# A change to a kernel

A Trainium2 kernel in raw Bass. Each change is traced through the code before it is run; then its result is given, and at the end why.

## The inputs

The reference program's inputs, by name, type and shape:

~~~text
L0_attn_hidden_states: float32 [1, 1024, 512]
L0_attn_Wq_a: float32 [512, 192]
L0_attn_q_a_ln_w: float32 [192]
L0_attn_Wq_b: float32 [192, 6144]
L0_attn_Wkv_a: float32 [512, 128]
L0_attn_kv_a_ln_w: float32 [64]
L0_attn_Wkv_b: float32 [64, 8192]
L0_attn_Wo: float32 [4096, 512]
L0_ffn_weight: float32 [512, 512]
L0_ffn_bias: float32 [512]
L0_ffn_lora_A: float32 [3, 16, 512]
L0_ffn_lora_B: float32 [3, 512, 16]
L0_ffn_lora_start_indices: int32 [4]
L1_attn_wq: float32 [512, 512]
L1_attn_bq: float32 [512]
L1_attn_wk: float32 [512, 128]
L1_attn_bk: float32 [128]
L1_attn_wv: float32 [512, 128]
L1_attn_bv: float32 [128]
L1_ffn_weight: float32 [512, 512]
L2_attn_w_q: float32 [512, 512]
L2_attn_w_k: float32 [512, 512]
L2_attn_w_v: float32 [512, 512]
L2_attn_w_o: float32 [512, 512]
L2_ffn_gate_w: float32 [1376, 512]
L2_ffn_up_w: float32 [1376, 512]
L2_ffn_down_w: float32 [512, 1376]
L2_ffn_gate_scale: float32 []
L2_ffn_up_scale: float32 []
L2_ffn_down_scale: float32 []
L3_attn_w_down: float32 [128, 512]
L3_attn_b_down: float32 [128]
L3_attn_w_up: float32 [512, 128]
L3_attn_b_up: float32 [512]
L3_attn_gate1: float32 []
L3_attn_hy_in_w: float32 [552, 128]
L3_attn_hy_conv_w: float32 [288, 1, 7]
L3_attn_hy_conv_b: float32 [288]
L3_attn_hy_dt_bias: float32 [4]
L3_attn_hy_A_log: float32 [4]
L3_attn_hy_D: float32 [4]
L3_attn_hy_fcD_w: float32 [4, 256]
L3_attn_hy_norm_w: float32 [256]
L3_attn_hy_out_w: float32 [128, 256]
L3_ffn_gate_w: float32 [8, 512]
L3_ffn_base_w: float32 [512, 512]
L3_ffn_base_b: float32 [512]
L3_ffn_lora_A: float32 [8, 16, 512]
L3_ffn_lora_B: float32 [8, 512, 16]
~~~

## The kernel

This version passes the check below. Parts that the changes do not touch are left out, as marked.

~~~python
from contextlib import ExitStack
import numpy as np
import concourse.bass as bass
from concourse import mybir
P = 128
T = 1024
NT = T // P
D = 512
KC = D // P
LN_EPS = 1e-5
ALU = mybir.AluOpType
ACT = mybir.ActivationFunctionType
# ... lines 13 to 19 left out
class Chip:
    def __init__(self, nc, ctx, consts):
# ... lines 22 to 26 left out
        self.ident = self.sb("ident", [P, P])
# ... lines 28 to 37 left out
        self.ps = ctx.enter_context(nc.psum_tensor("ps", [P, 8, 512], F32))
# ... lines 39 to 66 left out
def start(chip, x_dram):
# ... lines 68 to 70 left out
    with nc.Block() as block:
        @block.sync
        def _(sp):
# ... lines 74 to 76 left out
            sp.dma_start(chip.ident[:], chip.consts["ident"]).then_inc(s_load, 16)
# ... lines 78 to 82 left out
class Norms:
    def __init__(self, chip, residual, last, rows=None, src=None, turn_bank=None):
        self.chip, self.residual, self.last = chip, residual, last
# ... lines 86 to 90 left out
        self.order = [at for step in self.steps for at in step]
# ... lines 92 to 94 left out
        chip.spent(ln_stats=4 * N, ln_prepared=2 * N, ln_pow=N, ln_ready=N,
                   ln_moved=NT // 2 if residual else 0, ln_summed=NT if residual else 0, ln_scaled=NT,
                   ln_turned=0 if last else NT, ln_copied=0 if last else NT)
    def count(self, kind, at, each):
        return self.base[kind] + each * (self.order.index(at) + 1)
    def wait_tile(self, engine, kind, t):
        engine.wait_ge(self.chip.sem("ln_" + kind), self.base[kind] + t + 1)
    def statistics(self, dve, n, p):
        chip, nc = self.chip, self.chip.nc
# ... lines 104 to 115 left out
        pair = slice(2 * p, 2 * p + 2)
        nc.vector.tensor_scalar(chip.prepared[:, n, 1, pair], chip.moments[:, n, pair, 1], LN_EPS, None,
                                ALU.add).then_inc(s_prepared, 1)
        nc.vector.tensor_scalar(chip.prepared[:, n, 0, pair], chip.moments[:, n, pair, 0], -1.0, None,
                                ALU.mult).then_inc(s_prepared, 1)
    def add_scaled(self, dve, p):
        chip, nc = self.chip, self.chip.nc
# ... lines 123 to 133 left out
        chip, nc = self.chip, self.chip.nc
# ... lines 135 to 141 left out
    def gpsimd(self, pool):
        chip, nc = self.chip, self.chip.nc
        s_prepared, s_pow, s_ready, s_moved = (chip.sem("ln_" + n) for n in ("prepared", "pow", "ready", "moved"))
        moved = self.base["moved"]
        for n, p in self.order:
            pair = slice(2 * p, 2 * p + 2)
            pool.wait_ge(s_prepared, self.count("prepared", (n, p), 2) - 1)
            nc.gpsimd.tensor_tensor(chip.applied[:, n, 0, pair], chip.prepared[:, n, 1, pair],
# ... lines 150 to 152 left out
            if n:
                nc.gpsimd.tensor_tensor(chip.applied[:, n, 1, pair], chip.prepared[:, n, 0, pair],
                                        chip.applied[:, n, 0, pair], ALU.mult).then_inc(s_ready, 1)
                continue
            if self.last:
                nc.gpsimd.tensor_tensor(chip.spare[:], chip.prepared[:, n, 0, pair], chip.applied[:, n, 0, pair],
                                        ALU.mult).then_inc(s_moved, 1)
                pool.wait_ge(s_moved, moved + 1)
                nc.gpsimd.tensor_tensor(chip.applied[:, n, 1, pair], chip.spare[:], chip.offsets[:, pair],
                                        ALU.add).then_inc(s_ready, 1)
                pool.wait_ge(s_ready, self.count("ready", (n, p), 1))
            else:
                nc.gpsimd.tensor_tensor(chip.spare[:], chip.prepared[:, n, 0, pair], chip.applied[:, n, 0, pair],
                                        ALU.mult).then_inc(s_ready, 1)
                pool.wait_ge(s_ready, self.count("ready", (n, p), 1))
                nc.gpsimd.tensor_tensor(chip.offsets[:, pair], chip.offsets[:, pair], chip.spare[:],
# ... lines 169 to 172 left out
        chip, nc = self.chip, self.chip.nc
# ... lines 174 to 186 left out
        chip = self.chip
# ... lines 188 to 190 left out
    def tensor(self, pe):
        if self.last:
            return
        chip, nc = self.chip, self.chip.nc
        for t in range(NT):
            self.wait_tile(pe, "scaled", t)
            for c in range(KC):
                mm = nc.tensor.transpose(chip.ps[:, self.turn_bank(t), c * P:(c + 1) * P],
                                         chip.f[:, t, c * P:(c + 1) * P], chip.ident[:])
# ... lines 200 to 203 left out
        chip = self.chip
# ... lines 205 to 211 left out
    chip.normed = True
    return Norms(chip, True, chip.last, rows, src, turn_bank)
def renorm(chip, add_f, loads=None):
    if chip.normed:
        chip.normed = False
# ... lines 217 to 239 left out
        self.chip, self.name, self.mem = chip, name, ExitStack()
        self.side = chip.side
        chip.side = "right" if chip.side == "left" else "left"
# ... lines 243 to 247 left out
    def load(self, sp, dst, src):
        sp.dma_start(dst, src).then_inc(self.sem, 16)
# ... lines 250 to 270 left out
    nc, ps, yT = chip.nc, chip.ps, chip.yT
# ... lines 272 to 341 left out
def l1_ffn(chip, add_f):
    nc, ps, yT = chip.nc, chip.ps, chip.yT
# ... lines 344 to 348 left out
    with ExitStack() as mem:
# ... lines 350 to 357 left out
        with nc.Block() as block:
# ... lines 359 to 398 left out
            def _(pe):
                for o in range(KC):
                    pe.wait_ge(s_b, 2 + 6 * (o + 1))
                    for c in range(KC):
                        mm = nc.tensor.transpose(ps[:, o, c * P:(c + 1) * P], pos[:, o, c * P:(c + 1) * P],
                                                 chip.ident[:])
# ... lines 405 to 414 left out
def l2_ffn_weights(chip, a):
# ... lines 416 to 423 left out
    def loads(sp):
        for i, name in enumerate(("gs", "us", "ds")):
            sp.dma_start(w.sc[:, i:i + 1], a["l2f_" + name].partition_broadcast(P)).then_inc(w.s_s, 16)
        for i in range(3):
            cols = slice(w.cuts[i], w.cuts[i + 1])
            sp.dma_start(w.g[:, :, cols], weights_view(a["l2f_g"])[:, :, cols]).then_inc(w.s_w[i], 16)
            sp.dma_start(w.u[:, :, cols], weights_view(a["l2f_u"])[:, :, cols]).then_inc(w.s_w[i], 16)
# ... lines 431 to 434 left out
def l2_ffn(chip, add_f):
    nc, ps, yT = chip.nc, chip.ps, chip.yT
# ... lines 437 to 445 left out
    with ExitStack() as mem:
# ... lines 447 to 452 left out
        with nc.Block() as block:
            @block.tensor
            def _(pe):
                for n, (m, h) in enumerate(jobs):
                    M = P if m < FULL else REST
# ... lines 458 to 469 left out
                for t in range(NT):
                    if t >= 2:
                        pe.wait_ge(s_f, b_f + t - 1)
                    for m in range(NM):
                        M = P if m < FULL else REST
# ... lines 475 to 479 left out
            def _(act):
                act.wait_ge(s_s, 48)
                for n, (m, h) in enumerate(jobs):
                    M = P if m < FULL else REST
# ... lines 484 to 490 left out
            def _(dve):
                dve.wait_ge(s_s, 48)
                for n, (m, h) in enumerate(jobs):
                    M = P if m < FULL else REST
# ... lines 495 to 542 left out
def l3_attn(chip, add_f):
    nc, ps, yT = chip.nc, chip.ps, chip.yT
# ... lines 545 to 551 left out
    with ExitStack() as mem:
# ... lines 553 to 607 left out
        chip.spent(l3a_pe_done=2, l3a_pool_done=NT)
        for r in range(2):
            src = mid if r == 0 else u
            bp, ba, bv, bo = (chip.base("l3a_" + n) for n in ("pe_done", "act_done", "dve_done", "pool_done"))
            with nc.Block() as block:
                @block.tensor
                def _(pe):
# ... lines 615 to 638 left out
                    for t in range(NT):
                        pe.wait_ge(s_act, ba + 13 + t)
                        mm = nc.tensor.transpose(ps[:, t // 4, (t % 4) * P:(t % 4 + 1) * P], urow[:, t, :],
                                                 chip.ident[:])
# ... lines 643 to 744 left out
def l3_ffn(chip, add_f):
    nc, ps, yT = chip.nc, chip.ps, chip.yT
# ... lines 747 to 752 left out
    with ExitStack() as mem:
# ... lines 754 to 767 left out
        with nc.Block() as block:
            @block.tensor
            def _(pe):
# ... lines 771 to 776 left out
                for t in range(NT):
                    pe.wait_ge(s_lw, t + 1)
                    mm = nc.tensor.transpose(ps[:, 4 + t // 4, (t % 4) * P:(t % 4 + 1) * P], low[:, t, :],
                                             chip.ident[:])
# ... lines 781 to 849 left out
GROUPS = HEADS // GROUP
HALVES = 2
SPAN = T // HALVES
UNITS = GROUPS * HALVES
QT = NT // HALVES
STEPS = NT * 2
# ... lines 856 to 858 left out
ST_BANKS = 3
# ... lines 860 to 862 left out
TURN_STEP = STEPS - AHEAD + 2
PV_STEP = [(2 * j + 4, 2 * j + 5) for j in range(6)] + [(16, 17), (17, 18)]
OUT_STEP, TURN_OUT_STEP = 19, 21
def rows_out(chip, name, w):
    nc, ps, f, yT = chip.nc, chip.ps, chip.f, chip.yT
    s_row, b_row = chip.shared("rows", NT)
    s_t, s_c = (chip.sem(name + n) for n in ("_out_turned", "_out_copied"))
    with ExitStack() as mem:
        following = chip.next_weights()
        norms = stage_norms(chip, (s_row, b_row), lambda t: ps[:, t, :], lambda t: t)
        with nc.Block() as block:
# ... lines 874 to 879 left out
            def _(pe):
                for t in range(NT):
                    for c in range(KC):
                        mm = nc.tensor.transpose(ps[:, t, c * P:(c + 1) * P], f[:, t, c * P:(c + 1) * P], chip.ident[:])
# ... lines 884 to 895 left out
                    nc.scalar.copy(yT[:, :, t * P:(t + 1) * P],
                                   ps[:, t, :].rearrange("p (c q) -> p c q", c=KC)).then_inc(s_c, 1)
                norms.scalar(act)
            @block.gpsimd
            def _(pool):
                norms.gpsimd(pool)
            @block.vector
            def _(dve):
                for k in range(len(norms.steps)):
                    norms.vector(dve, k)
                norms.vector_end(dve)
def small_attn_weights(chip, a, name, kv_heads, rope):
    NV = kv_heads * HD
    w = Weights(chip, name)
    w.wq, w.wk, w.wv = w.sb("wq", [P, KC, D]), w.sb("wk", [P, KC, NV]), w.sb("wv", [P, KC, NV])
    if rope:
        w.bv = w.sb("bv", [P, NV])
        w.cos, w.sin = w.sb("cos", [P, T]), w.sb("sin", [P, T])
        w.bq, w.bk = w.sb("bq", [P, 4]), w.sb("bk", [P, 2])
    else:
        w.wo = w.sb("wo", [P, KC, D])
    w.transfers(8 if rope else 4)
    def loads(sp):
        w.load(sp, w.wq[:], weights_view(a[name + "_wq"]))
        w.load(sp, w.wk[:], weights_view(a[name + "_wk"]))
        w.load(sp, w.wv[:], weights_view(a[name + "_wv"]))
        if rope:
            w.load(sp, w.cos[:], a[name + "_cos"])
            w.load(sp, w.sin[:], a[name + "_sin"])
            w.load(sp, w.bq[:], a[name + "_bq"])
            w.load(sp, w.bk[0:64, :], a[name + "_bk"])
            w.load(sp, w.bv[:], a[name + "_bv"].partition_broadcast(P))
        else:
            w.load(sp, w.wo[:], weights_view(a[name + "_wo"]))
    w.loads = loads
    return w
def small_attn(chip, add_f, name, kv_heads, rope):
    nc, ps, f, yT = chip.nc, chip.ps, chip.f, chip.yT
    SCALE = float(HD) ** -0.5
    OWN_KEYS = kv_heads == HEADS
    KP = 2 if OWN_KEYS else 1
    NV = kv_heads * HD
    NP = 2 if rope else 1
    w = chip.take_ahead()
    renorm(chip, add_f)
    q_dram = nc.dram_tensor(f"{name}_q_parts", (2 * HD, HEADS, T), F32).ap()
    k_dram = nc.dram_tensor(f"{name}_k_parts", (2 * HD, kv_heads, T), F32).ap()
    with ExitStack() as mem:
        def sb(n, shape, dt=F32):
            return mem.enter_context(nc.sbuf_tensor(f"{name}_{n}", shape, dt, side=w.side))
        vext = sb("vext", [P, NT, kv_heads, 2 * HD])
        high, low = sb("high", [P, 2, NP, SPAN], F32R), sb("low", [P, 2, NP, SPAN], F32R)
        q = sb("q", [P, SLOTS, 2, T], F32R)
        k = sb("k", [P, SLOTS, KP, T], F32R)
        q_bits, k_bits = q[:].bitcast(F32), k[:].bitcast(F32)
        prob = sb("prob", [P, 4, GROUP, SPAN])
        osb = sb("osb", [P, SPAN])
        mx = sb("mx", [P, 2, 2, 2, QT, 2])
        mcol = sb("mcol", [P, 4 * QT])
        mrow = sb("mrow", [4 * QT, P], F32R)
        rden = sb("rden", [P, 2, QT, GROUP])
        if rope:
            tmp, res, ab = sb("tmp", [P, 4, SPAN]), sb("res", [P, 2, 2, SPAN]), sb("ab", [P, 2, 2, SPAN])
            s_bias, s_rot, s_pt, s_vb = (chip.sem(f"{name}_{n}") for n in ("biased", "rotated", "pool_rotated", "v_biased"))
        def by_heads(rows):
            return rows.rearrange("e h t -> h e t")
        units = []
        if rope:
            units.append((w.wk, w.bk, [0, 64], [0, 1], 64, k_dram[:, :, :]))
            for g in range(2):
                units.append((w.wq, w.bq, [(2 * i + g) * P for i in range(2)], [2 * i + g for i in range(2)], P,
                              q_dram[:, 16 * g:16 * g + 16, :]))
        else:
            for m in range(4):
                units.append((w.wk, None, [m * P], [0], P, k_dram[:, 8 * m:8 * m + 8, :]))
                units.append((w.wq, None, [m * P], [0], P, q_dram[:, 8 * m:8 * m + 8, :]))
        NU = len(units)
        NJ = 2 * NU
        JOB_PIECES = KC * NP
        UNIT_PIECES = 2 * JOB_PIECES
# ... lines 976 to 985 stand in the diff
        s_low, b_low = chip.shared("sa_qk_low", NP * NJ)
        stores = [chip.shared(f"sa_qk_stored{i}", 32 * NP * (NJ // 2)) for i in range(2)]
        s_first, b_first = chip.shared("sa_first_loaded", 16 * 8)
        LOADS = 16 * 8
        loaded = [chip.shared(f"sa_heads_loaded{i}", LOADS * len(range(i, GROUPS, SLOTS)) - (LOADS // 2 if i == 0 else 0))
                  for i in range(SLOTS)]
        placed = [chip.shared(f"sa_max_placed{i}", 64 * (UNITS // 2)) for i in range(2)]
        s_v, b_v = chip.shared("sa_v", NT)
        s_vout, b_vout = chip.shared("sa_v_out", NT)
        s_one, b_one = chip.shared("sa_ones", 2)
        s_vone, b_vone = chip.shared("sa_v_ones", 1)
        s_mm, b_mm = chip.shared("sa_max_scores", UNITS * PAIRS_OF_MAX)
        s_red, b_red = chip.shared("sa_reduced", UNITS * PAIRS_OF_MAX)
        s_neg, b_neg = chip.shared("sa_negated", UNITS)
        s_mt, b_mt = chip.shared("sa_max_turned", UNITS)
        s_mrow, b_mrow = chip.shared("sa_max_rows", UNITS)
        s_st, b_st = chip.shared("sa_scores", UNITS * STEPS)
        s_exp, b_exp = chip.shared("sa_exps", 2 * UNITS * STEPS)
        s_pv, b_pv = chip.shared("sa_pv", UNITS * NT)
        s_oev, b_oev = chip.shared("sa_o_out", UNITS)
        s_ot, b_ot = chip.shared("sa_o_turned", UNITS)
        s_rd, b_rd = chip.shared("sa_recip", UNITS)
        s_out, b_out = chip.shared("sa_o_done", UNITS)
        O = ps[:, ST_BANKS, :]
        V_BANKS = (0, 1, 2, 3) if rope else (2, 3, 0, 1)
        following = chip.next_weights() if rope else None
        def proj_bank(u, i, h):
            if rope:
                return 4 * (u % 2) + 2 * i + h
            return 2 * (u if u < 3 else (u - 3) % 2) + h
        def proj(J, i):
            u, h = divmod(J, 2)
            return ps[0:units[u][4], proj_bank(u, i, h), :]
        def wait_stored(engine, J):
            if J >= 2:
                s, b = stores[J % 2]
                engine.wait_ge(s, b + 32 * NP * (J // 2))
        max_at, turn_at = {}, {}
        ring = []
        for at in range(-1, TOTAL):
            for m in range(BEFORE) if at < 0 else [at + BEFORE]:
                if m < UNITS * PAIRS_OF_MAX:
                    max_at.setdefault(at, []).append(m)
                    ring.append(("pair", m))
                if at == -1 and m == FIRST_TURN:
                    ring.append(("turn", 0))
            if at >= 0 and at % STEPS == TURN_STEP and at // STEPS + 1 < UNITS:
                turn_at[at // STEPS + 1] = at
                ring.append(("turn", at // STEPS + 1))
            if at >= TURN_OUT_STEP and (at - TURN_OUT_STEP) % STEPS == 0:
                ring.append(("out", (at - TURN_OUT_STEP) // STEPS))
        ring.append(("out", UNITS - 1))
        ring_of = {job: r for r, job in enumerate(ring)}
        def banks(job):
            first = ST_BANKS + 1 + 2 * (ring_of[job] % RING)
            return ps[:, first:first + 2, :]
        def st(at, hf):
            return ps[:, (2 * at + hf) % ST_BANKS, :]
        def wait_bank(engine, job):
            r = ring_of[job] - RING
            if r < 0:
                if rope:
                    engine.wait_ge(s_rot, 6 * 4)
                else:
                    engine.wait_ge(s_low, b_low + 6)
                return
            kind, n = ring[r]
            if kind == "pair":
                engine.wait_ge(s_red, b_red + n + 1)
            elif kind == "out":
                engine.wait_ge(s_out, b_out + n + 1)
            else:
                engine.wait_ge(s_mrow, b_mrow + n + 1)
        def place(m):
            u, i = divmod(m, PAIRS_OF_MAX)
            p, rest = divmod(i, QT * 2)
            return u, p, rest // 2, rest % 2
        def v_rows(t):
            return ps[:, V_BANKS[t % 4], 0:NV].rearrange("p (h e) -> p h e", e=HD)
        def step_of(at):
            u, s = divmod(at, STEPS)
            return u, s // 2, s % 2
        pv_at = {}
        for u in range(UNITS):
            for j in range(NT):
                for c in range(2):
                    pv_at.setdefault(min(u * STEPS + PV_STEP[j][c], TOTAL - 1), []).append((u, j, c))
        def unit_ended(at, lag):
# ... lines 1074 to 1080 stand in the diff
                def store(J):
                    u, h = divmod(J, 2)
                    M, rows = units[u][4], units[u][5]
                    E = HD // NP
                    for i in range(NP):
                        sp.wait_ge(s_high, b_high + NP * J + i + 1)
                        sp.dma_start(by_heads(rows[E * i:E * i + E, :, SPAN * h:SPAN * h + SPAN]),
                                     high[0:M, J % 2, i, :].bitcast(F32)).then_inc(stores[J % 2][0], 16)
                        sp.wait_ge(s_low, b_low + NP * J + i + 1)
                        sp.dma_start(by_heads(rows[HD + E * i:HD + E * i + E, :, SPAN * h:SPAN * h + SPAN]),
                                     low[0:M, J % 2, i, :].bitcast(F32)).then_inc(stores[J % 2][0], 16)
                def stored(J):
                    for i in range(2):
                        s, b = stores[i]
                        sp.wait_ge(s, b + 32 * NP * ((J + 2 - i) // 2))
                def load_q(g, s, cols):
                    slot = g % SLOTS
                    for hf in range(2):
                        heads = slice(g * GROUP + hf, (g + 1) * GROUP, 2)
                        sp.dma_start(q_bits[64 * hf:64 * hf + 2 * HD, slot, :, cols], q_dram[:, heads, cols]).then_inc(s, 16)
                        sp.dma_start(q_bits[64 * hf + 2 * HD:64 * hf + 3 * HD, slot, :, cols],
                                     q_dram[0:HD, heads, cols]).then_inc(s, 16)
                def load_k(g, s):
                    slot = g % SLOTS
                    for hf in range(2):
                        heads = slice(g * GROUP + hf, (g + 1) * GROUP, 2) if OWN_KEYS else slice(g, g + 1)
                        sp.dma_start(k_bits[64 * hf:64 * hf + HD, slot, :, :], k_dram[0:HD, heads, :]).then_inc(s, 16)
                        sp.dma_start(k_bits[64 * hf + HD:64 * hf + 3 * HD, slot, :, :], k_dram[:, heads, :]).then_inc(s, 16)
                def load(g):
                    load_k(g, loaded[g % SLOTS][0])
                    load_q(g, loaded[g % SLOTS][0], slice(0, T))
                def place_max(u):
                    sp.wait_ge(s_mrow, b_mrow + u + 1)
                    g, half = divmod(u, HALVES)
                    for hf in range(2):
                        row = 64 * hf + MAX_ROW
                        for p in range(2):
                            rows = slice(QT * (2 * hf + p), QT * (2 * hf + p) + QT)
                            sp.dma_start(q_bits[row:row + 1, g % SLOTS, p, SPAN * half:SPAN * half + SPAN],
                                         mrow[rows, :].bitcast(F32)).then_inc(placed[u % 2][0], 16)
                store(0)
                store(1)
                stored(1)
                sp.wait_ge(s_one, b_one + 2)
                load_k(0, s_first)
                store(2)
                stored(2)
                load_q(0, s_first, slice(0, SPAN))
                store(3)
                stored(3)
                load_q(0, loaded[0][0], slice(SPAN, T))
                load(1)
                if rope:
                    load(2)
                    store(4)
                    place_max(0)
                    store(5)
# ... lines 1138 to 1147 stand in the diff
                    if u == 1 and following:
                        following.loads(sp)
                    place_max(u)
                    g, half = divmod(u, HALVES)
                    if half == 1 and SLOTS <= g + SLOTS - 1 < GROUPS:
                        sp.wait_ge(s_st, b_st + g * HALVES * STEPS)
                        load(g + SLOTS - 1)
            @block.gpsimd
            def _(pool):
                for hf in range(2):
                    nc.gpsimd.memset(k_bits[64 * hf + 32:64 * hf + 64, :, :, :], 1.0).then_inc(s_one, 1)
                pool.wait_ge(s_one, b_one + 2)
                nc.gpsimd.memset(vext[:, :, :, HD:2 * HD], 1.0).then_inc(s_vone, 1)
                if not rope:
                    return
                w.wait(pool)
                pool.wait_ge(s_rot, 6 * DIRECT)
                for J in range(DIRECT, NJ):
                    h, par, r = J % 2, J % 2, 6 * (J - DIRECT)
                    cols = slice(SPAN * h, SPAN * h + SPAN)
                    pool.wait_ge(s_bias, 2 * (J - DIRECT) + 2)
                    nc.gpsimd.tensor_tensor(tmp[:, 0, :], ab[:, par, 0, :], w.cos[:, cols], ALU.mult).then_inc(s_pt, 1)
                    nc.gpsimd.tensor_tensor(tmp[:, 1, :], ab[:, par, 1, :], w.sin[:, cols], ALU.mult).then_inc(s_pt, 1)
                    nc.gpsimd.tensor_tensor(tmp[:, 2, :], ab[:, par, 0, :], w.sin[:, cols], ALU.mult).then_inc(s_pt, 1)
                    nc.gpsimd.tensor_tensor(tmp[:, 3, :], ab[:, par, 1, :], w.cos[:, cols], ALU.mult).then_inc(s_pt, 1)
                    pool.wait_ge(s_high, b_high + NP * (J - 1))
                    pool.wait_ge(s_low, b_low + NP * J)
                    pool.wait_ge(s_pt, r + 4)
                    nc.gpsimd.tensor_tensor(res[:, par, 0, :], tmp[:, 0, :], tmp[:, 1, :], ALU.subtract).then_inc(s_pt, 1)
                    nc.gpsimd.tensor_tensor(res[:, par, 1, :], tmp[:, 2, :], tmp[:, 3, :], ALU.add).then_inc(s_pt, 1)
                    pool.wait_ge(s_pt, r + 6)
                    wait_stored(pool, J)
                    for i in range(NP):
                        pool.wait_ge(s_high, b_high + NP * J + i + 1)
                        nc.gpsimd.tensor_tensor(low[:, par, i, :], res[:, par, i, :], high[:, par, i, :],
                                                ALU.subtract).then_inc(s_low, 1)
                pool.wait_ge(s_vone, b_vone + 1)
                for t in range(NT):
                    pool.wait_ge(s_vout, b_vout + t + 1)
                    nc.gpsimd.tensor_tensor(vext[:, t, :, 0:HD], vext[:, t, :, 0:HD],
                                            w.bv[:].rearrange("p (h e) -> p h e", e=HD), ALU.add).then_inc(s_vb, 1)
            @block.tensor
            def _(pe):
                def project(n):
                    u, rest = divmod(n, UNIT_PIECES)
                    h, rest = divmod(rest, JOB_PIECES)
                    i, c = divmod(rest, KC)
                    wt, _, cols, _, M, _ = units[u]
                    if h == 0 and i == 0 and c == 0:
                        if rope and u == 2:
                            pe.wait_ge(s_rot, 6 * 2)
                        if not rope and u >= 3:
                            pe.wait_ge(s_low, b_low + 2 * (u - 2 if u < 5 else u - 1))
                    mm = nc.tensor.matmul(ps[0:M, proj_bank(u, i, h), :], wt[:, c, cols[i]:cols[i] + M],
                                          yT[:, c, SPAN * h:SPAN * h + SPAN], start=c == 0, stop=c == KC - 1)
                    if i == NP - 1 and c == KC - 1:
                        mm.then_inc(s_proj, 1)
                def v_product(n):
                    t, part = divmod(n, V_PIECES)
                    if part == 0:
                        if t >= 4:
                            pe.wait_ge(s_vout, b_vout + t - 3)
                        elif rope:
                            pe.wait_ge(s_bias, 4)
                        else:
                            pe.wait_ge(s_low, b_low + (NJ - 2 if t < 2 else NJ))
                    for c in range(KC // V_PIECES * part, KC // V_PIECES * (part + 1)):
                        mm = nc.tensor.matmul(ps[:, V_BANKS[t % 4], 0:NV], yT[:, c, t * P:(t + 1) * P], w.wv[:, c, :],
                                              start=c == 0, stop=c == KC - 1)
                    if part == V_PIECES - 1:
                        mm.then_inc(s_v, 1)
                def piece(n):
                    if n < QK_PIECES:
                        project(n)
                    elif n < PIECES:
                        v_product(n - QK_PIECES)
                def max_pair(m):
                    u, p, t, c = place(m)
                    g, half = divmod(u, HALVES)
                    slot, qt = g % SLOTS, half * QT + t
                    if m == 0:
                        pe.wait_ge(s_first, b_first + LOADS)
                    elif m == PAIRS_OF_MAX:
                        pe.wait_ge(loaded[0][0], loaded[0][1] + LOADS // 2)
                    elif m % (HALVES * PAIRS_OF_MAX) == 0:
# ... lines 1233 to 1238 stand in the diff
                                              k[rows, slot, p % KP, 512 * c:512 * c + 512], start=True, stop=True)
                    mm.then_inc(s_mm, 1)
                def max_turn(u):
                    pe.wait_ge(s_neg, b_neg + u + 1)
                    wait_bank(pe, ("turn", u))
                    nc.tensor.transpose(banks(("turn", u))[0:4 * QT, 0, 0:P], mcol[:], chip.ident[:]).then_inc(s_mt, 1)
                def scores(at):
                    u, j, p = step_of(at)
                    g, half = divmod(u, HALVES)
                    slot = g % SLOTS
                    if at % STEPS == 0:
                        s, b = placed[u % 2]
                        pe.wait_ge(s, b + 64 * (u // 2 + 1))
                    for hf in range(2):
                        rows = slice(64 * hf, 64 * hf + EXT)
                        mm = nc.tensor.matmul(st(at, hf), k[rows, slot, p % KP, j * P:(j + 1) * P],
                                              q[rows, slot, p, SPAN * half:SPAN * half + SPAN], start=True, stop=True)
                    mm.then_inc(s_st, 1)
                def pv(u, j, c):
                    g = u // HALVES
                    if j == 0 and c == 0 and u:
                        pe.wait_ge(s_oev, b_oev + u)
                    if j == 0 and c == 0 and not u:
                        if rope:
                            pe.wait_ge(s_vb, NT)
                        pe.wait_ge(s_vone, b_vone + 1)
                    pe.wait_ge(s_exp, b_exp + 2 * (u * STEPS + 2 * j + 2))
                    cut = slice(256 * c, 256 * c + 256)
                    for hh in range(GROUP):
                        mm = nc.tensor.matmul(O[32 * hh:32 * hh + 32, cut], vext[:, j, g * GROUP + hh if OWN_KEYS else g, :],
                                              prob[:, j % 4, hh, cut], start=j == 0 and c == 0,
# ... lines 1270 to 1275 stand in the diff
                    for t in range(QT):
                        mm = nc.tensor.transpose(banks(("out", n))[:, 0, t * P:(t + 1) * P], osb[:, t * P:(t + 1) * P], chip.ident[:])
                    mm.then_inc(s_ot, 1)
                w.wait(pe)
                for n in range(FIRST_PIECES):
# ... lines 1281 to 1295 stand in the diff
                        max_turn(at // STEPS + 1)
                    n = unit_ended(at, TURN_OUT_STEP)
                    if n is not None:
                        o_turn(n)
                    pe.wait_ge(s_exp, b_exp + 2 * at + 1)
                    if at + 1 < TOTAL:
                        scores(at + 1)
                    for job in pv_at.get(at, []):
                        pv(*job)
                o_turn(UNITS - 1)
            @block.scalar
            def _(act):
                def high_out(J, i):
                    M = units[J // 2][4]
                    if not rope:
                        act.wait_ge(s_proj, b_proj + J + 1)
                    elif J < DIRECT:
                        act.wait_ge(s_rot, 6 * J + (3 if i == 0 else 6))
                    else:
                        act.wait_ge(s_pt, 6 * (J - DIRECT) + 5 + i)
                    wait_stored(act, J)
                    nc.scalar.copy(high[0:M, J % 2, i, :], res[0:M, J % 2, i, :] if rope else proj(J, i)).then_inc(s_high, 1)
                def bias_out(J):
                    _, b, _, bc, _, _ = units[J // 2]
                    act.wait_ge(s_proj, b_proj + J + 1)
                    for i in range(NP):
                        nc.scalar.activation(ab[:, J % 2, i, :], proj(J, i), ACT.Identity,
                                             bias=b[:, bc[i]:bc[i] + 1]).then_inc(s_bias, 1)
                def v_out(t):
                    act.wait_ge(s_v, b_v + t + 1)
                    nc.scalar.copy(vext[:, t, :, 0:HD], v_rows(t)).then_inc(s_vout, 1)
                def max_out(u):
                    act.wait_ge(s_mt, b_mt + u + 1)
                    if u:
                        s, b = placed[(u - 1) % 2]
                        act.wait_ge(s, b + 64 * ((u - 1) // 2 + 1))
                    nc.scalar.copy(mrow[:], banks(("turn", u))[0:4 * QT, 0, 0:P]).then_inc(s_mrow, 1)
                def o_out(n):
                    act.wait_ge(s_pv, b_pv + NT * (n + 1))
                    nc.scalar.copy(osb[:], O).then_inc(s_oev, 1)
                w.wait(act)
                for J in range(DIRECT):
                    for i in range(NP):
                        high_out(J, i)
                if rope:
                    bias_out(4)
                    bias_out(5)
                    for i in range(NP):
                        high_out(4, i)
                    for t in range(NT):
                        v_out(t)
                    max_out(0)
                    for i in range(NP):
                        high_out(5, i)
                else:
                    for t in range(NT):
                        if t == 3:
                            max_out(0)
                        v_out(t)
                for at in range(TOTAL):
                    u, j, p = step_of(at)
                    act.wait_ge(s_st, b_st + at + 1)
                    used = u * NT + j - 3
                    if p == 0 and used > 0:
                        act.wait_ge(s_pv, b_pv + used)
                    for hf in range(2):
                        nc.scalar.activation(prob[:, j % 4, 2 * p + hf, :], st(at, hf), ACT.Exp,
                                             scale=SCALE).then_inc(s_exp, 1)
                        n = unit_ended(at, OUT_STEP)
                        if hf == 0 and n is not None:
                            o_out(n)
                    if at % STEPS == TURN_STEP + 1 and u + 1 < UNITS:
                        max_out(u + 1)
                o_out(UNITS - 1)
            @block.vector
            def _(dve):
                def rotate(J):
                    u, h = divmod(J, 2)
                    _, b, _, bc, M, _ = units[u]
                    cols = slice(SPAN * h, SPAN * h + SPAN)
                    def term(k, i, table):
                        nc.vector.scalar_tensor_tensor(out=tmp[0:M, k, :], in0=proj(J, i), scalar=b[0:M, bc[i]:bc[i] + 1],
                                                       in1=table[0:M, cols], op0=ALU.add, op1=ALU.mult).then_inc(s_rot, 1)
# ... lines 1379 to 1391 left out
                def low_out(J):
                    M = units[J // 2][4]
                    wait_stored(dve, J)
                    for i in range(NP):
                        dve.wait_ge(s_high, b_high + NP * J + i + 1)
                        nc.vector.tensor_tensor(low[0:M, J % 2, i, :], res[0:M, J % 2, i, :] if rope else proj(J, i),
                                                high[0:M, J % 2, i, :], ALU.subtract).then_inc(s_low, 1)
                def reduce_pair(m):
                    u, p, t, c = place(m)
                    dve.wait_ge(s_mm, b_mm + m + 1)
                    nc.vector.tensor_reduce(mx[:, u % 2, :, p, t, c], banks(("pair", m)), AX.X, ALU.max).then_inc(s_red, 1)
# ... lines 1403 to 1406 left out
                def finish(n):
                    g, half = divmod(n, HALVES)
                    dve.wait_ge(s_ot, b_ot + n + 1)
                    both = banks(("out", n))[:, 0, :].rearrange("p (t h e) -> p t h e", h=GROUP, e=2 * HD)
# ... lines 1411 to 1418 left out
                if rope:
# ... lines 1420 to 1423 left out
                for m in range(-1, BEFORE):
# ... lines 1425 to 1428 left out
                for at in range(TOTAL):
                    for m in max_at.get(at, []):
                        reduce_pair(m)
                    n = unit_ended(at, TURN_OUT_STEP)
                    if n is not None:
                        finish(n)
                finish(UNITS - 1)
    if not rope:
# ... lines 1437 to 1452 left out
    nc, ps = chip.nc, chip.ps
# ... lines 1454 to 1540 left out
def latents(chip, mem, add_f, a, qT0, qT1, kT, k_high, k_low, cext, pe_high, pe_low, pe_rest):
    nc, ps, yT = chip.nc, chip.ps, chip.yT
# ... lines 1543 to 1572 left out
    renorm(chip, add_f, loads=loads)
    chip.normed = False
    with nc.Block() as block:
        @block.tensor
        def _(pe):
# ... lines 1578 to 1586 left out
            for b in range(3):
                for t in range(NT):
                    src = kf[:, t, :] if b == 2 else qn[:, t, b * P:(b + 1) * P]
                    mm = nc.tensor.transpose(ps[:, 2 * b + t // 4, (t % 4) * P:(t % 4 + 1) * P], src, chip.ident[:])
# ... lines 1591 to 1665 left out
def mla_queries(chip, mem, a, qT0, qT1, pe_high, pe_low, pe_rest, q_dram, wo, q32, s_q, heads, cext):
    nc, ps = chip.nc, chip.ps
# ... lines 1668 to 1687 left out
    def wide(banks):
        return banks.rearrange("p b n -> p (b n)")
# ... lines 1690 to 1695 left out
    with nc.Block() as block:
        @block.sync
        def _(sp):
            def load(p):
                def ld(dst, src):
                    sp.dma_start(dst, src).then_inc(s_ld[p % SLOTS], 16)
                two = slice(2 * p, 2 * p + 2)
                ld(wqn[:, p % SLOTS], a["l0a_wqnT"][two].rearrange("h p r -> p h r"))
                ld(wk[:, p % SLOTS], a["l0a_wkT"][two].rearrange("h p r -> p h r"))
                ld(wv[:, p % SLOTS], a["l0a_wvT"][two].rearrange("h p r -> p h r"))
                ld(woh[:, p % SLOTS], a["l0a_wo"][two].rearrange("h p r -> p h r"))
# ... lines 1707 to 1734 left out
        def _(pe):
# ... lines 1736 to 1743 left out
            def project(banks, high, low, rest):
                for c in range(2):
                    cut = slice(512 * c, 512 * c + 512)
                    nc.tensor.matmul(banks[:, c, :], high, n_high[:, 0, cut], start=True, stop=False)
                    nc.tensor.matmul(banks[:, c, :], high, n_low[:, 0, cut], start=False, stop=False)
                    nc.tensor.matmul(banks[:, c, :], low, n_high[:, 0, cut], start=False, stop=False)
                    nc.tensor.matmul(banks[:, c, :], rest, n_high[:, 1, cut], start=False, stop=False)
                    mm = nc.tensor.matmul(banks[:, c, :], rest, n_low[:, 1, cut], start=False, stop=True)
# ... lines 1752 to 1755 left out
            for p in range(PAIRS):
                s = p % SLOTS
                pair = slice(P * p, P * p + P)
# ... lines 1759 to 1761 left out
                project(pe_banks(p), pe_high[:, pair], pe_low[:, pair], pe_rest[:, pair]).then_inc(s_pe, 1)
# ... lines 1763 to 1821 left out
        def _(dve):
# ... lines 1823 to 1835 left out
            for p in range(PAIRS):
# ... lines 1837 to 1852 left out
                if p == LATE + 3:
                    dve.wait_ge(s_hq, 3)
                    nc.vector.tensor_tensor(heads.c_low[:], cext[:, :, 0:heads.CV], heads.c_high[:], ALU.subtract)
                    nc.vector.tensor_copy(heads.unit[:], chip.ident[:])
                    nc.vector.tensor_copy(heads.mask[:], heads.mask16[:])
def mla_heads(chip, mem, tiles, k_high, k_low, q_dram, q32, s_q, o_dram, s_in, s_ost):
    nc, ps = chip.nc, chip.ps
# ... lines 1860 to 1879 left out
    O = ps[:, 4:6, :].rearrange("p b n -> p (b n)")
    s_ph, s_pl = (chip.sem("l0h_" + n) for n in ("exps_high", "exps_low"))
    NH = MLA_HEADS
    OV = O[0:CV, :]
# ... lines 1884 to 1887 left out
    with nc.Block() as block:
        @block.sync
        def _(sp):
            def load(n, par, early=False):
                if not early:
                    sp.wait_ge(s_low, n - 3)
                sp.dma_start(q32[:, par, :], q_dram[bass.ds(n, 1)].rearrange("h p t -> p (h t)")).then_inc(s_q[par], 16)
            def store_pair(pair, heads):
                sp.wait_ge(s_on, heads)
                sp.dma_start(o_dram[pair].rearrange("a p t -> p (a t)"), oT[:]).then_inc(s_ost, 16)
# ... lines 1898 to 1925 left out
        def _(pe):
# ... lines 1927 to 1945 left out
            def max_turn(h, par):
                pe.wait_ge(s_neg, h + 1)
                nc.tensor.transpose(bank(par, NMAX)[:, 0:P], mcol[:], chip.ident[:]).then_inc(s_mt, 1)
# ... lines 1949 to 2027 left out
        def _(act):
# ... lines 2029 to 2048 left out
            def lift(h):
                act.wait_ge(s_pv, h * NT + NT)
                nc.scalar.copy(osum[:], O[0:KV_RANK + 1, :]).then_inc(s_os, 1)
# ... lines 2052 to 2061 left out
        def _(dve):
# ... lines 2063 to 2082 left out
            def finish(h, par, pair, stored=True):
                dve.wait_ge(s_rb, h * 16 + 16)
                if par == 0 and stored:
                    dve.wait_ge(s_ost, pair * 16)
# ... lines 2087 to 2092 left out
            finish(0, 0, 0, stored=False)
# ... lines 2094 to 2106 left out
def program(nc, a, out):
    with ExitStack() as ctx:
        chip = Chip(nc, ctx, a)
        chip.out = out
# ... lines 2111 to 2119 left out
        for layer, following in zip(LAYERS, LAYERS[1:] + (None,)):
# ... lines 2121 to 2126 left out
            if layer == "L1_attn":
                small_attn(chip, add_f, "l1a", kv_heads=8, rope=True)
            if layer == "L1_ffn":
                l1_ffn(chip, add_f)
            if layer == "L2_attn":
                small_attn(chip, add_f, "l2a", kv_heads=HEADS, rope=False)
# ... lines 2133 to 2143 left out
def kernel(**inputs):
# ... lines 2145 to 2149 left out
    h = {"x": g["L0_attn_hidden_states"], "ident": _np.eye(P, dtype=_np.float32)}
    if "L0_ffn" in LAYERS:
        h.update(l0f_w=g["L0_ffn_weight"].T, l0f_bias=g["L0_ffn_bias"],
                 l0f_a=g["L0_ffn_lora_A"].reshape(48, D).T,
                 l0f_b=g["L0_ffn_lora_B"].transpose(0, 2, 1).reshape(48, D),
                 l0f_starts=g["L0_ffn_lora_start_indices"],
                 l0f_want=(_np.arange(48) // 16 + 2).astype(_np.float32).reshape(48, 1))
    if "L1_ffn" in LAYERS:
        h.update(l1f_w=g["L1_ffn_weight"])
    if "L2_ffn" in LAYERS:
        h.update(l2f_g=g["L2_ffn_gate_w"].T, l2f_u=g["L2_ffn_up_w"].T, l2f_dn=g["L2_ffn_down_w"].T,
                 l2f_gs=g["L2_ffn_gate_scale"].reshape(1), l2f_us=g["L2_ffn_up_scale"].reshape(1),
                 l2f_ds=g["L2_ffn_down_scale"].reshape(1))
    if "L3_attn" in LAYERS:
        p = "L3_attn_"
        h.update(l3a_wd=g[p + "w_down"].T, l3a_bd=g[p + "b_down"], l3a_wu=g[p + "w_up"].T, l3a_bu=g[p + "b_up"],
                 l3a_gate=g[p + "gate1"].reshape(1), l3a_in=g[p + "hy_in_w"].T,
                 l3a_cw=g[p + "hy_conv_w"][:, 0, 6].reshape(-1, 1), l3a_cb=g[p + "hy_conv_b"].reshape(-1, 1),
                 l3a_d=g[p + "hy_D"], l3a_fc=g[p + "hy_fcD_w"].T, l3a_nw=g[p + "hy_norm_w"].reshape(-1, 1),
                 l3a_out=g[p + "hy_out_w"].T)
    if "L3_ffn" in LAYERS:
        h.update(l3f_g=g["L3_ffn_gate_w"].T, l3f_w=g["L3_ffn_base_w"].T, l3f_bias=g["L3_ffn_base_b"],
                 l3f_a=g["L3_ffn_lora_A"].reshape(P, D).T,
                 l3f_b=g["L3_ffn_lora_B"].transpose(0, 2, 1).reshape(P, D),
                 l3f_iota=_np.arange(8, dtype=_np.float32))
    import ml_dtypes as _ml
    h.update(ident16=_np.eye(P).astype(_ml.bfloat16))
# ... lines 2177 to 2179 left out
        h.update(l1a_wq=g[p + "wq"].reshape(D, HEADS, 2, 8).transpose(0, 2, 1, 3).reshape(D, D),
                 l1a_bq=g[p + "bq"].reshape(HEADS, 2, 8).transpose(1, 0, 2).reshape(4, P).T,
                 l1a_wk=g[p + "wk"].reshape(D, 8, 2, 8).transpose(0, 2, 1, 3).reshape(D, P),
                 l1a_bk=g[p + "bk"].reshape(8, 2, 8).transpose(1, 0, 2).reshape(2, 64).T,
                 l1a_wv=g[p + "wv"], l1a_bv=g[p + "bv"],
                 l1a_cos=_np.tile(cos, (16, 1)), l1a_sin=_np.tile(sin, (16, 1)))
    if "L2_attn" in LAYERS:
        p = "L2_attn_"
        h.update(l2a_wq=g[p + "w_q"].T, l2a_wk=g[p + "w_k"].T, l2a_wv=g[p + "w_v"].T, l2a_wo=g[p + "w_o"].T)
# ... lines 2189 to 2198 left out
        h.update(l0a_wa=_np.concatenate([g[p + "Wq_a"], wkva[:, :KV_RANK], wkva[:, KV_RANK:][:, turn]], 1),
                 l0a_wkv=g[p + "kv_a_ln_w"], l0a_wqn=q_scale,
                 l0a_cos_t=cos.T.reshape(NT, P, HALF).transpose(1, 0, 2),
                 l0a_sin_t=sin.T.reshape(NT, P, HALF).transpose(1, 0, 2),
                 l0a_cosT=_np.concatenate([cos, cos]), l0a_sinT=_np.concatenate([-sin, sin]),
                 l0a_mask=_np.triu(_np.full((P, P), -1e30), 1).astype(_ml.bfloat16),
# ... lines 2205 to 2219 left out
~~~

## The check

Each version is built for the chip and then run in the instruction-level simulator with its race detector on. The run must end, and the outputs must be finite and agree with the reference within bounds. A version can fail by a data race, a semaphore race, a deadlock, NaN or inf, wrong values, a read of memory that it has not written, or a refusal by the build. The simulator fills memory that was never written with NaN and refuses most reads of bytes that still belong to an earlier tile.

## Change 1, to the kernel above

~~~diff
--- before.py
+++ after.py
@@ -976,10 +976,13 @@
         V_PIECES = 1 if rope else KC
         QK_PIECES = UNIT_PIECES * NU
         PIECES = QK_PIECES + V_PIECES * NT
-        FIRST_PIECES, EACH = (38, 1) if rope else (24, 3)
+        FIRST_PIECES = 38 if rope else 36
         DIRECT = 4 if rope else NJ
         TOTAL = UNITS * STEPS
         BEFORE = PAIRS_OF_MAX + AHEAD
+        BETWEEN = 18 if rope else BEFORE
+        upto = [FIRST_PIECES + -(-(PIECES - FIRST_PIECES) * min(m, BETWEEN) // BETWEEN) for m in range(BEFORE + 1)]
+        TAIL = TOTAL - STEPS
         FIRST_TURN = PAIRS_OF_MAX + 1
         s_proj, b_proj = chip.shared("sa_qk", NJ)
         s_high, b_high = chip.shared("sa_qk_high", NP * NJ)
@@ -1074,7 +1077,7 @@
             u, off = divmod(at - lag, STEPS)
             return u if off == 0 and 0 <= u < UNITS else None
         def after_pair(piece):
-            return max(-1, -(-(piece + 1 - FIRST_PIECES) // EACH) - 1)
+            return -1 if piece < FIRST_PIECES else min(m for m in range(BEFORE) if piece < upto[m + 1])
         with nc.Block() as block:
             @block.sync
             def _(sp):
@@ -1138,10 +1141,10 @@
                 else:
                     for J in range(4, 8):
                         store(J)
-                    stored(7)
-                    load(2)
                     for J in range(8, NJ):
                         store(J)
+                    stored(NJ - 1)
+                    load(2)
                     place_max(0)
                 stored(NJ - 1)
                 for u in range(1, UNITS):
@@ -1233,6 +1236,8 @@
                         s, b = loaded[slot]
                         pe.wait_ge(s, b + LOADS * (g // SLOTS + 1) - (LOADS // 2 if slot == 0 else 0))
                     wait_bank(pe, ("pair", m))
+                    if BETWEEN < m < BEFORE:
+                        idle(banks(("pair", m))[:, 0, :], 256)
                     for hf in range(2):
                         rows = slice(64 * hf, 64 * hf + MAX_ROW)
                         mm = nc.tensor.matmul(banks(("pair", m))[:, hf, :], q[rows, slot, p, qt * P:(qt + 1) * P],
@@ -1270,6 +1275,8 @@
                                               stop=j == NT - 1 and c == 1)
                     if c == 1:
                         mm.then_inc(s_pv, 1)
+                def idle(to, cols):
+                    nc.tensor.matmul(to[:, 512 - cols:512], chip.ident[:], chip.x[:, 0, 0:cols], start=True, stop=True)
                 def o_turn(n):
                     pe.wait_ge(s_oev, b_oev + n + 1)
                     wait_bank(pe, ("out", n))
@@ -1281,15 +1288,19 @@
                     piece(n)
                 for m in range(BEFORE):
                     max_pair(m)
-                    for n in range(FIRST_PIECES + EACH * m, FIRST_PIECES + EACH * m + EACH):
+                    for n in range(upto[m], upto[m + 1]):
                         piece(n)
                     if m == FIRST_TURN:
                         max_turn(0)
-                for n in range(FIRST_PIECES + EACH * BEFORE, PIECES):
-                    piece(n)
                 pe.wait_ge(s_vout, b_vout + NT)
                 scores(0)
                 for at in range(TOTAL):
+                    if at < PV_STEP[0][0]:
+                        idle(O, 256)
+                    if at == TAIL:
+                        wait_bank(pe, ("out", UNITS - 1))
+                    if at >= TAIL:
+                        idle(banks(("out", UNITS - 1))[:, 1, :], 128)
                     for m in max_at.get(at, []):
                         max_pair(m)
                     if turn_at.get(at // STEPS + 1) == at and at % STEPS == TURN_STEP:
~~~

### Trace

**Step 1: the hunks.**
- Constants: `FIRST_PIECES` becomes 36 without rope (was 24). `EACH` goes. `BETWEEN`, the list `upto` and `TAIL = TOTAL - STEPS` are new.
- `after_pair`: now read from `upto`; it places DVE follow-up work.
- SP, no rope: `load(2)` moves from after `stored(7)` to after the stores 8..15 and `stored(NJ - 1)`.
- `max_pair`: `idle` into the pair's first bank for `BETWEEN < m < BEFORE`.
- New `idle`: a matmul of `chip.ident` with `chip.x[:, 0, 0:cols]` into the last `cols` columns of a bank.
- PE main line: pieces by `upto`; the trailing piece loop goes; `idle(O, 256)` for early `at`; from `TAIL`, a `wait_bank` and `idle` into bank 1 of `("out", UNITS - 1)`.

**Step 2: numbers.** HD 16, HEADS 32 and GROUP 4 fit the shapes, so GROUPS 8, UNITS 16, STEPS 16, TOTAL 256, PAIRS_OF_MAX 16. `AHEAD` is left out; the old 24 + 3·24 = 96 fits AHEAD = 8, BEFORE = 24, TURN_STEP = 10. Without rope: NJ 16, QK_PIECES 64, PIECES 64 + 32 = 96. With rope: NJ 6, QK_PIECES 48, PIECES 56. The ring uses banks 4-5 and 6-7, `O` is bank 3, and scores use 0..2.

**Step 3: are all pieces issued once?** `-(-(x) * min // BETWEEN)` is a ceiling. Rope: `upto[m] = 38 + min(m, 18)`, ending at 56, and `after_pair(piece)` is `piece - 38`, the old value. No rope: `upto[m] = 36 + ceil(2.5 m)`: 36, 39, 41, 44, ..., `upto[24] = 96`. The ranges meet and end at PIECES, so the removed tail loop had nothing left. `min(...)` never sees an empty sequence, since piece 95 < 96.

**Step 4: projection banks without rope.** Pieces 0..35 cover u = 0..3 and J = 8. u = 3 waits `s_low` for 2, u = 4 for 4; banks 0..3 are reused only after their readers. DVE's work for J 0..8 now falls at -1 if the left-out lines 1425 to 1428 follow `after_pair`, as its name and its unchanged use suggest. J = 8 needs J = 6 stored; SP reaches `store(6)` without any wait on pairs. So `s_low` gets to 9 before pair 0. Pair 0 waits for `b_low + 6`, which covers u = 2 in banks 4-5.
Middle: u = 5 begins at piece 40, after pair 1, and wants 8, already given. u = 6 begins at piece 48, after pair 4, and wants 10; J = 9 ends at piece 39, `after_pair` 1. u = 7, piece 56, after pair 8, wants 12; J = 11 ends at piece 47, after pair 4. Each need comes later than its supply.

**Step 5: can V and the first turn lock up?** `v_product` at t = 0 is piece 64, after pair 11, and wants 14 lows; J = 13 ends at piece 55, after pair 7. t = 2 is piece 72, after pair 14, and wants 16; J = 15 ends at piece 63, after pair 10.
The ring has turn 0 at index 18, so pair 19 at index 20 waits for `s_mrow` 1. ACT does `max_out(0)` only after `v_out(0..2)`, which needs pieces through 75. Before pair 19 PE has issued `upto[19] = 36 + 48 = 84`. Enough. In the other direction, t = 7 wants `s_vout` 4, which comes after `max_out(0)`; piece 92 is issued after pair 22, beyond the turn at 17. t = 4 (piece 80) wants only `v_out(0)`. No cycle there.
Rope: ACT does all eight `v_out` before `max_out(0)`; `upto[18] = 56`, so all pieces precede pair 19.

**Step 6: the moved `load(2)`.** `stored(15)` waits 256 on both store semaphores: (17 - 0)//2 = 8 and (17 - 1)//2 = 8, times 32, equal to the total of the eight jobs on each. Group 2 needs heads 8..11, J 4..7, a subset of what is stored. Its first user is pair 64 at `at` = 40, which waits on the slot's full count. Nothing before `stored(15)` on SP needs pairs beyond step 5's, and `place_max(0)` still follows. `scores(0)` waits for that placement. The increments and counts are unchanged, only later.

**Step 7: operands of `idle`.** `chip.ident` is [P, P], used as a float transpose operand. K = 128, M = 128, at most 256 columns, output within one PSUM bank: legal. The definition of `chip.x` is in left-out lines; its name, shape and dtype are not decided here. No printed instruction in this block writes x; the residual work of `renorm` belongs to an earlier stage. The function `idle` is defined before `w.wait(pe)`, hence before `max_pair` is called.

**Step 8: `idle` in `max_pair`.** Rope pairs 19..23 only; without rope BETWEEN equals BEFORE, so none. It follows `wait_bank`, so the previous reader of the bank is done. The real matmul for `hf` = 0 then has `start=True` over all 512 columns of the same bank. Could the two PE writes overlap as different row tiles? The idle one occupies all 128 rows, so it leaves no separate sub-array for the next to run in beside it, and the Trainium skill's "TensorE: Matmul & The Clock Gate" has matmuls finishing in program order. DVE reads only after `s_mm`, attached to the last real matmul. The leftover is overwritten.

**Step 9: `idle(O, 256)` at `at` = 0..3.** Bank 3 was a V bank (t = 3, 7 with rope; t = 1, 5 without) and earlier a projection bank. PE has passed `pe.wait_ge(s_vout, b_vout + NT)`, and the V products waited for the projection readers. Idle sets the bits in columns 256..511. Does pv(0, 0, 1) with `start=False` then add onto x? pv(0, 0, 0) runs at `at` = 4 with `start=True` on each of four quadrants; per "PSUM — Partial Sum Buffer" that clears the bits of the whole bank in the quadrant. pv for c = 1 comes at 5 and overwrites. No stale sum. At 4 the idle stops, so no idle falls between.

**Step 10: the tail.** Ring end: pair 254 (230), pair 255 (231), turn 15 (234), out 14 (245), out 15. Out 15 shares banks with turn 15 and pair 254. At 240 `wait_bank` asks for `s_mrow` 16, made by `max_out(15)` at ACT's `at` = 235, whose score and turn PE has issued already. Its `placed` wait is for unit 14, which PE passed at `scores(224)`. No deadlock.
The second bank's last reader, `reduce_pair(254)`, was awaited by PE in `max_turn(15)`. During 240..255, out 14 lies in the other pair of banks, and DVE's `finish` reads `[:, 0, :]`. `o_turn(15)` writes only `[:, 0, :]`. Nothing reads the idle bank. Other values of AHEAD down to 4 still put `max_out(15)` at 239 or earlier.

**Step 11: weighing.** No fault found. The riskiest new access is idle's write into bank 3 beside the accumulation, closed by `start=j == 0 and c == 0` after the idles and by the `s_vout` wait before them. What remains open is the unseen `chip.x` and the hidden DVE lines that use `after_pair`. The forecast is a pass.

Verdict before the run: it passes the check (chance of passing: 88 in 100).

### Result

The version passed the check. It also gave the right result on a Trainium2 chip.

## Why change 1 passed

A near version failed with a data race:

~~~text
PsumBankConflict: PSUM bank conflict (core 0): PE WRITE(ps) and the earlier Activation READ(ps) both use PSUM bank 3, partitions 0-31, and nothing orders them: the earlier instruction is Activation instruction #804 and engine PE is only synchronized with Activation instructions through #800.
Prior Instruction I-8002 : ACT TensorCopy wait:S[sa_v]>=8 out=[dt.float32@l1a_vext_set+1792:[[2048, 128], [32, 8], [1, 16]]] in=[dt.float32@ps_set+1536:[[4096, 128], [1, 128]]]  update:S[sa_v_out]++1
[cut]
~~~

From that version to this one:

~~~diff
--- before.py
+++ after.py
@@ -1237,4 +1237,6 @@
                         pe.wait_ge(s, b + LOADS * (g // SLOTS + 1) - (LOADS // 2 if slot == 0 else 0))
                     wait_bank(pe, ("pair", m))
+                    if BETWEEN < m < BEFORE:
+                        idle(banks(("pair", m))[:, 0, :], 256)
                     for hf in range(2):
                         rows = slice(64 * hf, 64 * hf + MAX_ROW)
@@ -1291,6 +1293,4 @@
                     if m == FIRST_TURN:
                         max_turn(0)
-                    if m >= BETWEEN:
-                        idle(O, 256)
                 pe.wait_ge(s_vout, b_vout + NT)
                 scores(0)
~~~

The easiest break is an `idle` write into bank 3 while ACT still reads V rows there. The near version did that: `if m >= BETWEEN: idle(O, 256)` ran inside the pair loop, before `pe.wait_ge(s_vout, b_vout + NT)`. Its message names an ACT read of bank 3 (offset 1536 = 3 · 512) writing `vext` at 1792 = 7 · 256, which is `v_out(7)`. ACT had reached #804, while PE was synchronized only through #800, likely `v_out(3)`, the one `v_product(7)` waits for. The idle columns 256..511 and the read columns 0..127 are disjoint. The PSUM skill page makes the bank and quadrant the unit of collision, and the message applies it.

The likely pair is m = 18. Its `wait_bank` concerns pair 17, whereas pair 19 waits for `s_mrow`, which ACT raises after all eight `v_out`.

Here that idle is gone from bank 3. The new one, `idle(banks(("pair", m))[:, 0, :], 256)`, follows `wait_bank` and goes into the bank the pair itself is about to overwrite. The remaining `idle(O, 256)` stands behind the `s_vout` wait, and `start=j == 0 and c == 0` on the first `pv` discards what it left.

The trace in hindsight. The forecast was right. Step 9 decided it, with step 8: the `s_vout` wait guards bank 3, and `wait_bank` guards the pair banks. Step 2's AHEAD = 8 is a guess from left-out lines; the piece counts of steps 4 and 5 and the pair times of steps 6 and 10 rest on it. Step 4 also assumes that the hidden DVE lines follow `after_pair`, and step 7 left the shape and dtype of `chip.x` open. The pass settles that `chip.x` is usable there and that the DVE placement does not deadlock; it does not confirm the value 8. The near version's fault is absent here.

To carry over. When filler matmuls are added to keep PE busy, check for each one that PE has already waited for the last ACT or DVE reader of that whole PSUM bank, even if the columns are disjoint, and that a `start=True` write follows before anything reads the result.
